# A change to a kernel

A Trainium2 kernel in raw Bass for eight cores. Each change is traced through the code before it is run; then its result is given, and at the end why.

## The inputs

From the reference program:

~~~python
kernel_name = 'mk_adj_ffn_d1_adj_r2_beff75'
_drawn_inputs = setup_inputs
def setup_inputs(seed: int=0):
    np.random.seed(seed)
    _w = jnp.asarray
    def _rec_inputs():
        import jax
        import jax.numpy as jnp
        _gk = jax.random.key(seed)
        x = -0.0002928 + 1 * jax.random.normal(jax.random.fold_in(_gk, 1), (4096, 256), jnp.float32)
        _a = jax.random.bernoulli(jax.random.fold_in(_gk, 2), 0.000488281, (4096, 4096))
        _a = jnp.logical_or(_a, jnp.swapaxes(_a, -1, -2))
        _a = jnp.logical_or(_a, jnp.eye(4096, dtype=bool))
        _af = _a.astype(jnp.float32)
        _af = _af * jax.random.uniform(jax.random.fold_in(_gk, 3), (4096, 4096), jnp.float32, 0.05, 5.41998)
        adj = _af
        return (x, adj)
    x, adj = _rec_inputs()
    def _L0_gnn_setup():
        import jax, jax.numpy as jnp
        import numpy as np
        N = 4096
        D = 256
        EPS = 1e-12
        key = jax.random.key(seed)
        k1, k2 = jax.random.split(key)
        cur = jax.random.normal(k1, (N, D), dtype=jnp.float32)
        incidence_m = jax.random.normal(k2, (N, N), dtype=jnp.float32)
        return {'cur': cur, 'incidence_m': incidence_m}
    _L0_gnn_all = _L0_gnn_setup()
    _L0_gnn_in = {k: v for k, v in _L0_gnn_all.items() if k in ()}
    del _L0_gnn_all
    def _L0_ffn_setup():
        import jax, jax.numpy as jnp
        import numpy as np
        MAX_THRESHOLD = 0.25
        B, S, D, E = (8, 2048, 256, 8)
        key = jax.random.key(seed)
        ks = jax.random.split(key, 5)
        scale = 1.0 / np.sqrt(D)
        return {'inputs': jax.random.normal(ks[0], (B, S, D), dtype=jnp.float32), 'W_gate': jax.random.normal(ks[1], (D, E), dtype=jnp.float32) * scale, 'b_gate': jnp.zeros((E,), dtype=jnp.float32), 'W_thr': jax.random.normal(ks[2], (D, 1), dtype=jnp.float32) * scale, 'b_thr': jnp.zeros((1,), dtype=jnp.float32), 'W_exp': jax.random.normal(ks[3], (E, D, D), dtype=jnp.float32) * scale, 'b_exp': jnp.zeros((E, D), dtype=jnp.float32)}
    _L0_ffn_all = _L0_ffn_setup()
    _L0_ffn_in = {k: v for k, v in _L0_ffn_all.items() if k in ('W_gate', 'b_gate', 'W_thr', 'b_thr', 'W_exp', 'b_exp')}
    del _L0_ffn_all
    return {'x': x, 'adj': adj, 'L0_ffn_W_gate': _L0_ffn_in['W_gate'], 'L0_ffn_b_gate': _L0_ffn_in['b_gate'], 'L0_ffn_W_thr': _L0_ffn_in['W_thr'], 'L0_ffn_b_thr': _L0_ffn_in['b_thr'], 'L0_ffn_W_exp': _L0_ffn_in['W_exp'], 'L0_ffn_b_exp': _L0_ffn_in['b_exp']}
def setup_inputs(seed=0):
    import zlib
    import numpy as np
    out = dict(_drawn_inputs(seed))
    spreads = {'L0_ffn_b_gate': (0.0, 0.1), 'L0_ffn_b_exp': (0.0, 0.1)}
    factors = {}
    for name, (base, spread) in spreads.items():
        noise = np.random.default_rng([zlib.crc32(name.encode()), seed]).standard_normal(out[name].shape)
        drawn = base * np.exp(spread * noise) if base else spread * noise
        out[name] = jnp.asarray(drawn.astype(out[name].dtype))
    for name, factor in factors.items():
        out[name] = (out[name] * factor).astype(out[name].dtype)
    return out
~~~

## The kernel

This version passes the check below. Parts that the changes do not touch are left out, as marked.

~~~python
from contextlib import ExitStack
import numpy as np
import concourse.bass as bass
import concourse.mybir as mybir
from concourse.bass_utils import run_bass_kernel_spmd
F32 = mybir.dt.float32
F32R = mybir.dt.float32r
BF16 = mybir.dt.bfloat16
ALU = mybir.AluOpType
ACT = mybir.ActivationFunctionType
AX = mybir.AxisListType
P = 128
CORES = 8
N = 4096
D = 256
E = 8
LN_EPS = 1e-5
NORM_EPS = 1e-12
MAX_THRESHOLD = 0.25
ROWS = N // CORES
G = ROWS // P
J = N // P
DH = D // P
ONES = 2
DX = D + ONES
NG = E + 1
NGP = NG + 1
PAIR = 2
PAIRS = E // PAIR
W_QUARTERS = 4
B_LOW = 32
B_ROWS = B_LOW + PAIRS
ROW_PAIR = 2
STAT = 3
SHARED = 3
JOINED = SHARED
CHUNK = 2
CHUNKS = J // CHUNK
WIDTH = CHUNK * SHARED * P
TILE = 1024
TILE_BLOCKS = TILE // P
TILES = J // TILE_BLOCKS
SIZE = [WIDTH] * CHUNKS + [TILE] * TILES
STEPS = len(SIZE)
FIRST_UNIT = [sum(SIZE[:s]) // P for s in range(STEPS + 1)]
RING = 24
ADJ_RING = 4
X_RING = 8
def place(s):
    first = FIRST_UNIT[s] % RING * P
    assert first + SIZE[s] <= RING * P
    return slice(first, first + SIZE[s])
def steps_over(s):
    return min(n for n in range(s + 1) if FIRST_UNIT[n] >= FIRST_UNIT[s + 1] - RING)
BATCHES = (tuple(range(SHARED)), (JOINED,))
EXPERTS = [(g, q) for batch in BATCHES for q in range(PAIRS) for g in batch]
LAST = len(EXPERTS) - 1
TILE_LOAD_AT = (1, 3, 5, 7)
OTHERS_LOAD_AT = 6
OWN_LOAD_AT = 10
W_LOAD_AT = (13, 15)
SIGNS_AT = (2, 4, 6, 7)
COUNT_JOINED_AT = 7
BOUND_JOINED_AT = 9
INVERSE_JOINED_AT = 11
DIAG_AT = 10
SPREAD_AT = 9
SCALE_MASK_AT = (11, 11, 13, 14)
JOIN_AT = (12, 12, 14, 15)
GATE_HIGH_AT = 8
GATE_LOW_AT = 8
B_HIGH_AT = 9
B_LOW_AT = 12
WARM_UP = 24
TURN_AT = (24, 28)
def build_program():
    nc = bass.Bass("TRN2", target_bir_lowering=False)
    x_all = nc.dram_tensor("x_all", [P, J // ROW_PAIR, D * ROW_PAIR], F32, kind="ExternalInput").ap()
    x_own = nc.dram_tensor("x_own", [P, G, D], F32, kind="ExternalInput").ap()
    adj_shared = nc.dram_tensor("adj_shared", [P, CHUNKS, WIDTH], F32, kind="ExternalInput").ap()
    adj_joined = nc.dram_tensor("adj_joined", [P, TILES, TILE], F32, kind="ExternalInput").ap()
    w_exp = nc.dram_tensor("w_exp", [P, DH, E * D], F32, kind="ExternalInput").ap()
    b_exp = nc.dram_tensor("b_exp", [PAIRS, PAIR * D], F32, kind="ExternalInput").ap()
    gate = nc.dram_tensor("gate", [P, DH, NG], F32, kind="ExternalInput").ap()
    gate_b = nc.dram_tensor("gate_b", [1, NG], F32, kind="ExternalInput").ap()
    out = nc.dram_tensor("out", [P, G, D], F32, kind="ExternalOutput").ap()
    with ExitStack() as ctx:
        def sb(name, shape, dt=F32):
            return ctx.enter_context(nc.sbuf_tensor(name, shape, dt))
        def sem(name):
            return ctx.enter_context(nc.semaphore(name))
# ... lines 92 to 95 left out
        xn_lo = sb("xn_lo", [P, J, D], F32R)
# ... lines 97 to 100 left out
        w_lo = sb("w_lo", [P, DH, E * D], F32R)
        scratch = sb("scratch", [P, J * P], BF16)
        idle_in = scratch[:, 0:512]
        signs = scratch
        mask_scaled = scratch[:, :].bitcast(F32)
        work = sb("work", [P, SHARED, D])
        b_in = work[:, :, :].rearrange("p g d -> p (g d)")[:, 0:PAIR * D]
        rows = b_in.rearrange("p (q i) -> p q i", q=PAIRS)
        b_parts = sb("b_parts", [P, PAIR * D], F32R)
        b_rows = sb("b_rows", [P, PAIRS, P], F32R)
        stats0 = sb("stats0", [P, J, STAT])
        rstd0 = sb("rstd0", [P, J])
        shift0 = sb("shift0", [P, J])
        ident = sb("ident", [P, P])
        ones = sb("ones", [P, P])
        ones_16 = sb("ones_16", [P, P], BF16)
# ... lines 117 to 120 left out
        x1 = sb("x1", [P, G, D])
# ... lines 122 to 140 left out
        minus_top = sb("minus_top", [P, G])
        expd = sb("expd", [P, G, NG])
        total = sb("total", [P, G])
        thr_bias = sb("thr_bias", [P, G])
        weight = sb("weight", [P, G, E])
        wsum = sb("wsum", [P, 3, G])
        weight_n = sb("weight_n", [P, G, E])
        bank = [ctx.enter_context(nc.psum_tensor(f"bank{k}", [P, 512], F32)) for k in range(8)]
        agg = [bank[0], bank[2], bank[4], bank[6]]
        agg_m = [bank[1], bank[3], bank[5]]
        idle_out = bank[7][:, :]
        sign_sum = bank[7][:, 0:ONES]
        inv_spread = bank[7][:, P:2 * P]
        turned = [bank[k][:, 0:D] for k in (7, 0, 1, 7)]
        gate_out = [bank[3][:, 0:SHARED * 2 * NGP], bank[7][:, D:D + 2 * NGP]]
        FFN_BANKS = (2, 4, 5, 0, 1, 3)
        LAST_BANK = 6
        x_landed = [sem(f"x_landed{k}") for k in range(CHUNKS)]
        adj_landed = [sem(f"adj_landed{s}") for s in range(STEPS)]
        w_landed = [sem(f"w_landed{q}") for q in range(W_QUARTERS)]
        own_landed = sem("own_landed")
        gate_landed = sem("gate_landed")
        gate_zeroed = sem("gate_zeroed")
        gate_b_landed = sem("gate_b_landed")
        b_landed = sem("b_landed")
# ... lines 166 to 183 left out
        joined = sem("joined")
        w_hi_ready = sem("w_hi_ready")
        w_lo_ready = sem("w_lo_ready")
        gate_hi_ready = sem("gate_hi_ready")
        gate_lo_ready = sem("gate_lo_ready")
        b_zeroed = sem("b_zeroed")
        rows_step = sem("rows_step")
        b_rows_ready = sem("b_rows_ready")
        b_hi_ready = sem("b_hi_ready")
        b_parts_ready = sem("b_parts_ready")
        bound_joined = sem("bound_joined")
        bounded = sem("bounded")
        inverse_joined = sem("inverse_joined")
        inverse_ready = sem("inverse_ready")
# ... lines 198 to 202 left out
        added = sem("added")
# ... lines 204 to 213 left out
        logits_ready = sem("logits_ready")
# ... lines 215 to 220 left out
        weights_ready = sem("weights_ready")
        experts_ready = sem("experts_ready")
        combined = sem("combined")
        CONSTS = 7
        DEV_STEPS = 4
        def blocks_of(k):
            return slice(k * CHUNK, (k + 1) * CHUNK)
        def arrived(s):
            return adj_in[:, s % ADJ_RING, :] if s < CHUNKS else adj_tile[:, s - CHUNKS, :]
        def x_landing(k):
            return x_in[:, k % X_RING, :]
        def x_chunk(k):
            return x_landing(k).rearrange("p (d t) -> p t d", t=ROW_PAIR)
        def groups_of(b):
            return slice(BATCHES[b][0], BATCHES[b][-1] + 1)
        def combined_by(n):
            return PAIR * (n + 1)
        def w_place(q):
            return x_in[:, 2 * q:2 * q + 2, :].rearrange("p k e -> p (k e)")
        def w_quarter(t, q):
            h, part = divmod(q, 2)
            return t[:, h, part * TILE:(part + 1) * TILE]
        block = ctx.enter_context(nc.Block())
        @block.sync
        def _(sp):
            def load_x(k):
                if k >= X_RING:
                    sp.wait_ge(xn_lo_ready, k - X_RING + 1)
                sp.dma_start(x_landing(k), x_all[:, k, :]).then_inc(x_landed[k], 16)
            def load_adj(k):
                if k >= ADJ_RING:
                    sp.wait_ge(adj_lo_ready, k - ADJ_RING + 1)
                    sp.wait_ge(mask_ready, k - ADJ_RING + 1)
                sp.dma_start(arrived(k), adj_shared[:, k, :]).then_inc(adj_landed[k], 16)
            def load_tile(i):
                sp.dma_start(arrived(CHUNKS + i), adj_joined[:, i, :]).then_inc(adj_landed[CHUNKS + i], 16)
            def load_w(q):
                sp.wait_ge(xn_lo_ready, CHUNKS - X_RING + 2 * q + 2)
                sp.dma_start(w_place(q), w_quarter(w_exp, q)).then_inc(w_landed[q], 16)
            load_x(0)
            for k in range(CHUNKS):
                if k + 1 < CHUNKS:
                    load_x(k + 1)
                load_adj(k)
                if k in TILE_LOAD_AT:
                    load_tile(TILE_LOAD_AT.index(k))
                if k in W_LOAD_AT:
                    load_w(W_LOAD_AT.index(k))
                if k == OTHERS_LOAD_AT:
                    sp.wait_ge(b_zeroed, 1)
                    for row in (0, B_LOW):
                        sp.dma_start(b_in[row:row + PAIRS, :], b_exp).then_inc(b_landed, 16)
                    sp.wait_ge(gate_zeroed, 1)
                    sp.dma_start(gate_raw[:, :, 0:NG], gate).then_inc(gate_landed, 16)
                    sp.dma_start(gate_bias[:, :], gate_b.to_broadcast([P, NG])).then_inc(gate_b_landed, 16)
                if k == OWN_LOAD_AT:
                    sp.dma_start(x1[:, :, :], x_own).then_inc(own_landed, 16)
            for q in range(len(W_LOAD_AT), W_QUARTERS):
                load_w(q)
            for g in range(G):
                sp.wait_ge(combined, combined_by(EXPERTS.index((g, PAIRS - 1))))
                sp.dma_start(out[:, g, :], x1[:, g, :]).then_inc(stored, 16)
            sp.wait_ge(stored, 16 * G)
        @block.gpsimd
        def _(pool):
            nc.gpsimd.memset(minus_half[:, :], -0.5).then_inc(const_step, 1)
            nc.gpsimd.memset(sign_bias[:, :], -2.0 ** -120).then_inc(const_step, 1)
            nc.gpsimd.memset(ones[:, :], 1.0).then_inc(const_step, 1)
            nc.gpsimd.memset(ones_16[:, :], 1.0).then_inc(const_step, 1)
            nc.gpsimd.memset(half_16[:, 0:ONES], 0.5).then_inc(const_step, 1)
            nc.gpsimd.memset(half_16[:, ONES:2 * ONES], N / 2 / P).then_inc(const_step, 1)
            nc.gpsimd.memset(xn_hi[:, :, D:DX].bitcast(F32), 1.0).then_inc(ones_ready, 1)
            nc.gpsimd.memset(ident[:, :], 0.0)
            nc.gpsimd.memset(gate_raw[:, :, :], 0.0).then_inc(gate_zeroed, 1)
            nc.gpsimd.memset(b_in, 0.0).then_inc(b_zeroed, 1)
            def deviations(k):
                b = blocks_of(k)
                done = DEV_STEPS * k
                pool.wait_ge(stats0_done, k + 1)
                nc.gpsimd.tensor_scalar(rstd0[:, b], stats0[:, b, 2], 1 / D, LN_EPS, ALU.mult, ALU.add).then_inc(dev0_step, 1)
                nc.gpsimd.tensor_scalar(shift0[:, b], stats0[:, b, 1], -1.0, 0.0, ALU.mult, ALU.add).then_inc(dev0_step, 1)
                pool.wait_ge(dev0_step, done + 2)
                nc.gpsimd.tensor_tensor(rstd0[:, b], rstd0[:, b], minus_half[:, b], ALU.pow).then_inc(dev0_step, 1)
                pool.wait_ge(dev0_step, done + 3)
                nc.gpsimd.tensor_tensor(shift0[:, b], shift0[:, b], rstd0[:, b], ALU.mult).then_inc(dev0_step, 1)
            def b_low():
                part = b_parts[B_LOW:B_ROWS, :]
                pool.wait_ge(b_hi_ready, 1)
                pool.wait_ge(dev0_step, DEV_STEPS * (B_LOW_AT + 1))
                nc.gpsimd.tensor_tensor(part, b_in[B_LOW:B_ROWS, :], part.bitcast(F32), ALU.subtract).then_inc(b_parts_ready, 1)
                pool.wait_ge(b_parts_ready, 1)
            def pick_rows():
                pool.wait_ge(b_parts_ready, 1)
                nc.gpsimd.memset(rows, 0.0).then_inc(rows_step, 1)
                for i, row in enumerate((0, B_LOW)):
                    pool.wait_ge(rows_step, i + 1)
                    nc.gpsimd.affine_select(out=rows, in_=rows, compare_op=ALU.not_equal, fill=1.0, base=-row,
                                            pattern=[[-1, PAIRS], [0, P]], channel_multiplier=1).then_inc(rows_step, 1)
            def inverse_norms(groups):
                return nc.gpsimd.tensor_tensor(inv_norm[:, groups], count_least[:, groups],
                                               minus_half[:, 0:groups.stop - groups.start], ALU.pow)
            def inverse_deviation(g):
                pool.wait_ge(var_ready, g + 1)
                nc.gpsimd.tensor_scalar(rstd[:, g:g + 1], mean_var[:, g, 1:2], LN_EPS, None, ALU.add).then_inc(eps_added, 1)
                pool.wait_ge(eps_added, g + 1)
                nc.gpsimd.tensor_tensor(rstd[:, g:g + 1], rstd[:, g:g + 1], minus_half[:, 0:1], ALU.pow).then_inc(rstd_ready, 1)
            for k in range(CHUNKS):
                deviations(k)
                if k == 4:
                    nc.gpsimd.affine_select(out=ident[:, :], in_=ident[:, :], compare_op=ALU.not_equal, fill=1.0, base=0,
                                            pattern=[[-1, P]], channel_multiplier=1).then_inc(const_step, 1)
                if k == INVERSE_JOINED_AT:
                    pool.wait_ge(bound_joined, 1)
                    inverse_norms(slice(JOINED, G)).then_inc(inverse_joined, 1)
                if k == B_LOW_AT:
                    b_low()
            pick_rows()
            pool.wait_ge(bounded, SHARED)
            inverse_norms(groups_of(0)).then_inc(inverse_ready, 1)
            for g in range(G):
                inverse_deviation(g)
        @block.scalar
        def _(act):
            def high(s):
                if s < CHUNKS:
                    act.wait_ge(adj_landed[s], 16)
                else:
                    act.wait_ge(joined, s - CHUNKS + 1)
                if steps_over(s):
                    act.wait_ge(step_done, steps_over(s))
                nc.scalar.activation(adj_hi[:, place(s)], arrived(s), ACT.Copy).then_inc(adj_hi_ready, 1)
            def normalise_x(k):
                act.wait_ge(dev0_step, DEV_STEPS * (k + 1))
                for t in range(CHUNK):
                    j = k * CHUNK + t
                    part = x_chunk(k)[:, t, :]
                    nc.scalar.activation(part, part, ACT.Identity, bias=shift0[:, j:j + 1], scale=rstd0[:, j:j + 1]
                                         ).then_inc(xn_ready, 1)
                act.wait_ge(xn_ready, (k + 1) * CHUNK)
                nc.scalar.activation(xn_hi[:, blocks_of(k), 0:D], x_chunk(k), ACT.Copy).then_inc(xn_hi_ready, 1)
            def signs_of(i):
                act.wait_ge(adj_landed[CHUNKS + i], 16)
                if i == 0:
                    act.wait_ge(step_done, 1)
                nc.scalar.activation(signs[:, i * TILE:(i + 1) * TILE], arrived(CHUNKS + i), ACT.Sign,
                                     bias=sign_bias[:, 0:1], scale=2.0 ** 100).then_inc(signs_ready, 1)
            def gate_high():
                act.wait_ge(gate_landed, 16)
                nc.scalar.activation(gate_hi, gate_raw[:, :, :], ACT.Copy).then_inc(gate_hi_ready, 1)
            def b_high():
                act.wait_ge(b_landed, 32)
                nc.scalar.activation(b_parts[:, :], b_in, ACT.Copy).then_inc(b_hi_ready, 1)
            def pair_rows():
                act.wait_ge(rows_step, 3)
                nc.scalar.activation(b_rows[:, :, :], rows, ACT.Copy).then_inc(b_rows_ready, 1)
            def w_high(q):
                act.wait_ge(w_landed[q], 16)
                nc.scalar.activation(w_quarter(w_hi, q), w_place(q), ACT.Copy).then_inc(w_hi_ready, 1)
            def turn_high(g):
                act.wait_ge(x2_turned, g + 1)
                nc.scalar.activation(x2_hi[:, g, :], turned[g], ACT.Copy).then_inc(x2_hi_ready, 1)
            def exponents(b):
                act.wait_ge(top_ready, b + 1)
                for g in BATCHES[b]:
                    nc.scalar.activation(expd[:, g, 0:E], logits[:, g, 0:E], ACT.Exp, bias=minus_top[:, g:g + 1],
                                         accum_out=total[:, g:g + 1])
                nc.scalar.activation(expd[:, groups_of(b), E:NG], logits[:, groups_of(b), E:NG], ACT.Tanh, scale=-0.5
                                     ).then_inc(exp_ready, 1)
            def choose(b):
                act.wait_ge(bias_ready, b + 1)
                for g in BATCHES[b]:
                    nc.scalar.activation(weight[:, g, :], expd[:, g, 0:E], ACT.Relu, bias=thr_bias[:, g:g + 1],
                                         scale=2 / MAX_THRESHOLD, accum_out=wsum[:, 0, g:g + 1]).then_inc(chosen, 1)
            act.wait_ge(const_step, 2)
            nc.scalar.activation(table_out[:, :], sign_bias[:, :], ACT.Exp)
            high(0)
            for k in range(CHUNKS):
                normalise_x(k)
                if k + 1 < CHUNKS:
                    high(k + 1)
# ... lines 401 to 403 left out
                    gate_high()
                if k == B_HIGH_AT:
                    b_high()
            w_high(0)
            w_high(1)
            high(CHUNKS)
            pair_rows()
            w_high(2)
            high(CHUNKS + 1)
            w_high(3)
            high(CHUNKS + 2)
            high(CHUNKS + 3)
            for g in BATCHES[0]:
                turn_high(g)
            exponents(0)
            choose(0)
            turn_high(JOINED)
            exponents(1)
            choose(1)
        @block.vector
        def _(dve):
            def statistics_x(k):
                dve.wait_ge(x_landed[k], 16)
                pair = stats0[:, blocks_of(k), :].rearrange("p t i -> p (t i)")
                nc.vector.bn_stats(pair, x_landing(k)).then_inc(stats0_done, 1)
            def low_x(k):
                dve.wait_ge(xn_hi_ready, k + 1)
                nc.vector.tensor_tensor(xn_lo[:, blocks_of(k), :], x_chunk(k), xn_hi[:, blocks_of(k), 0:D].bitcast(F32),
                                        ALU.subtract).then_inc(xn_lo_ready, 1)
            def masks(k):
                dve.wait_ge(adj_landed[k], 16)
                if steps_over(k):
                    dve.wait_ge(step_done, steps_over(k))
                nc.vector.tensor_scalar(mask[:, place(k)], arrived(k), 0.0, None, ALU.is_gt).then_inc(mask_ready, 1)
            def low(s):
                dve.wait_ge(adj_hi_ready, s + 1)
# ... lines 440 to 443 left out
            def bound_joined_count():
                dve.wait_ge(sign_sum_ready, 1)
                nc.vector.tensor_scalar(count_least[:, JOINED:G], sign_sum[:, 0:1], NORM_EPS ** 2, None, ALU.max
                                        ).then_inc(bound_joined, 1)
            def diagonal():
                dve.wait_ge(const_step, CONSTS)
                dve.wait_ge(inverse_joined, 1)
                nc.vector.tensor_scalar(inv_diag[:, :], ident[:, :], inv_norm[:, JOINED:G], None, ALU.mult
                                        ).then_inc(diag_ready, 1)
            def blocks(t):
                return t.rearrange("p (b r) -> p b r", r=P)
            def scaled(i):
                return mask_scaled[:, i % 2 * TILE:(i % 2 + 1) * TILE]
# ... lines 457 to 463 left out
            def join(i):
                dve.wait_ge(mask_scaled_ready, i + 1)
                nc.vector.tensor_tensor(arrived(CHUNKS + i), arrived(CHUNKS + i), scaled(i), ALU.add).then_inc(joined, 1)
            def w_low(q):
                dve.wait_ge(w_hi_ready, q + 1)
                nc.vector.tensor_tensor(w_quarter(w_lo, q), w_place(q), w_quarter(w_hi, q).bitcast(F32), ALU.subtract
                                        ).then_inc(w_lo_ready, 1)
            def gate_low():
                dve.wait_ge(gate_hi_ready, 1)
                nc.vector.tensor_tensor(gate_lo, gate_raw[:, :, :], gate_hi.bitcast(F32), ALU.subtract
                                        ).then_inc(gate_lo_ready, 1)
            def bound_counts():
                dve.wait_ge(step_done, CHUNKS)
                for g in BATCHES[0]:
                    nc.vector.tensor_scalar(count_least[:, g:g + 1], agg_m[g][:, D:D + 1], NORM_EPS ** 2, None, ALU.max
                                            ).then_inc(bounded, 1)
            def counts():
                for g in BATCHES[0]:
                    nc.vector.tensor_copy(count[:, g:g + 1], agg_m[g][:, D:D + 1]).then_inc(counted, 1)
# ... lines 483 to 495 left out
            def inverse_degree_joined():
                dve.wait_ge(step_done, STEPS)
                nc.vector.reciprocal(inv_degree[:, JOINED:G], agg[JOINED][:, D:D + 1]).then_inc(inv_degree_ready, 1)
# ... lines 499 to 503 left out
            def add_masked(g):
                dve.wait_ge(masked_scale_ready, 1)
                dve.wait_ge(added_first, g + 1)
                nc.vector.scalar_tensor_tensor(x1[:, g, :], agg_m[g][:, 0:D], masked_scale[:, g:g + 1], x1[:, g, :],
                                               ALU.mult, ALU.add).then_inc(added, 1)
            def add_joined():
                dve.wait_ge(inv_degree_ready, 2)
                nc.vector.scalar_tensor_tensor(x1[:, JOINED, :], agg[JOINED][:, 0:D], inv_degree[:, JOINED:G],
                                               x1[:, JOINED, :], ALU.mult, ALU.add).then_inc(added, 1)
            def statistics(g):
                dve.wait_ge(added, g + 1)
                nc.vector.bn_stats(stats[:, g, :], x1[:, g, :]).then_inc(stats_ready, 1)
            def variance(g):
                dve.wait_ge(stats_ready, g + 1)
                nc.vector.bn_aggr(mean_var[:, g, :], stats[:, g, :]).then_inc(var_ready, 1)
            def normalise(g):
                dve.wait_ge(rstd_ready, g + 1)
                if g == 0:
                    dve.wait_ge(b_rows_ready, 1)
                if g == JOINED:
                    dve.wait_ge(x2_turned, 1)
                nc.vector.tensor_scalar(work[:, g % SHARED, :], x1[:, g, :], mean_var[:, g, 0:1], rstd[:, g:g + 1],
                                        ALU.subtract, ALU.mult).then_inc(xn2_ready, 1)
            def turn_low(g):
                dve.wait_ge(x2_hi_ready, g + 1)
                nc.vector.tensor_tensor(x2_lo[:, g, :], turned[g], x2_hi[:, g, :].bitcast(F32), ALU.subtract
                                        ).then_inc(x2_lo_ready, 1)
            def top(b):
                groups, n = groups_of(b), len(BATCHES[b])
                if b == 0:
                    dve.wait_ge(gate_b_landed, 16)
                dve.wait_ge(gate_ready, b + 1)
                products = gate_out[b].rearrange("p (g e) -> p g e", g=n)
                nc.vector.tensor_tensor(logits_lo[:, groups, :], products[:, :, NGP:NGP + NG],
                                        gate_bias[:, :].unsqueeze(1).to_broadcast([P, n, NG]), ALU.add
                                        ).then_inc(logits_lo_ready, 1)
                dve.wait_ge(logits_lo_ready, b + 1)
                nc.vector.tensor_tensor(logits[:, groups, :], products[:, :, 0:NG], logits_lo[:, groups, :], ALU.add
                                        ).then_inc(logits_ready, 1)
                dve.wait_ge(logits_ready, b + 1)
                nc.vector.tensor_reduce(minus_top[:, groups], logits[:, groups, 0:E], AX.X, ALU.max, negate=True
                                        ).then_inc(top_ready, 1)
            def thresholds(b):
                groups = groups_of(b)
                dve.wait_ge(exp_ready, b + 1)
                nc.vector.scalar_tensor_tensor(thr_bias[:, groups], expd[:, groups, E], 1.0, total[:, groups],
                                               ALU.subtract, ALU.mult).then_inc(bias_ready, 1)
            def weights(b):
                groups = groups_of(b)
                dve.wait_ge(chosen, groups.stop)
                nc.vector.scalar_tensor_tensor(wsum[:, 1, groups], wsum[:, 0, groups], 0.0, wsum[:, 0, groups],
                                               ALU.is_equal, ALU.add).then_inc(guarded, 1)
                dve.wait_ge(guarded, b + 1)
                nc.vector.reciprocal(wsum[:, 2, groups], wsum[:, 1, groups]).then_inc(inv_wsum_ready, 1)
                dve.wait_ge(inv_wsum_ready, b + 1)
                for g in BATCHES[b]:
                    nc.vector.tensor_scalar(weight_n[:, g, :], weight[:, g, :], wsum[:, 2, g:g + 1], None, ALU.mult
                                            ).then_inc(weights_ready, 1)
            def combine(n):
                g, q = EXPERTS[n]
                dve.wait_ge(weights_ready, g + 1)
                for i in range(PAIR):
                    e = q * PAIR + i
                    products = bank[FFN_BANKS[n % len(FFN_BANKS)]][:, i * D:(i + 1) * D]
                    if n == LAST:
                        products = bank[LAST_BANK if i else FFN_BANKS[n % len(FFN_BANKS)]][:, 0:D]
                        dve.wait_ge(experts_ready, n + i + 1)
                    elif i == 0:
                        dve.wait_ge(experts_ready, n + 1)
                    if i:
                        dve.wait_ge(combined, PAIR * n + 1)
                    elif (g, q - 1) in EXPERTS:
                        dve.wait_ge(combined, combined_by(EXPERTS.index((g, q - 1))))
                    nc.vector.scalar_tensor_tensor(x1[:, g, :], products, weight_n[:, g, e:e + 1], x1[:, g, :],
                                                   ALU.mult, ALU.add).then_inc(combined, 1)
            nc.vector.memset(idle_in, 0.0).then_inc(idle_zeroed, 1)
            statistics_x(0)
            statistics_x(1)
            for k in range(CHUNKS):
                masks(k)
# ... lines 584 to 633 left out
            top(0)
            normalise(JOINED)
            thresholds(0)
            weights(0)
            combine(0)
            turn_low(JOINED)
            for n in range(1, 4):
                combine(n)
            top(1)
            combine(4)
            thresholds(1)
            combine(5)
            weights(1)
            for n in range(6, len(EXPERTS)):
                combine(n)
        @block.tensor
        def _(pe):
            def multiply_tile(s, j, at, g):
                a_hi, a_lo, m = (t[:, place(s).start + at:place(s).start + at + P] for t in (adj_hi, adj_lo, mask))
                x_hi, x_lo = xn_hi[:, j, :], xn_lo[:, j, :]
                start, stop = j == 0, j == J - 1
                nc.tensor.matmul(agg[g][:, 0:DX], a_hi, x_hi, start=start, stop=False)
                nc.tensor.matmul(agg[g][:, 0:D], a_hi, x_lo, start=False, stop=False)
                mm = nc.tensor.matmul(agg[g][:, 0:DX], a_lo, x_hi, start=False, stop=stop)
                if g != JOINED:
                    nc.tensor.matmul(agg_m[g][:, 0:DX], m, x_hi, start=start, stop=False)
                    mm = nc.tensor.matmul(agg_m[g][:, 0:D], m, x_lo, start=False, stop=stop)
                if at + P == SIZE[s]:
                    mm.then_inc(step_done, 1)
            def count_signs():
                pe.wait_ge(signs_ready, TILES)
# ... lines 665 to 669 left out
            def spread():
                pe.wait_ge(bound_joined, 1)
                pe.wait_ge(diag_ready, 1)
                nc.tensor.matmul(inv_spread, ones[:, :], inv_diag[:, :], start=True, stop=True).then_inc(spread_ready, 1)
            def turn(g):
                pe.wait_ge(xn2_ready, g + 1)
                if g == 0:
                    pe.wait_ge(joined, TILES)
                elif g == 1:
                    pe.wait_ge(added, 1)
                elif g == JOINED:
                    pe.wait_ge(x2_lo_ready, 1)
                for h in range(DH):
                    mm = nc.tensor.transpose(turned[g][:, h * P:(h + 1) * P], work[:, g % SHARED, h * P:(h + 1) * P], ident[:, :])
                mm.then_inc(x2_turned, 1)
            def gates(b):
                if b == 0:
                    pe.wait_ge(gate_lo_ready, 1)
                    pe.wait_ge(added, 2)
                pe.wait_ge(x2_lo_ready, groups_of(b).stop)
                for k, g in enumerate(BATCHES[b]):
                    at = k * 2 * NGP
                    for h in range(DH):
                        x_hi, x_lo = (t[:, g, h * P:(h + 1) * P] for t in (x2_hi, x2_lo))
                        nc.tensor.matmul(gate_out[b][:, at:at + 2 * NGP], x_hi, gate_parts[:, h, :], start=(h == 0), stop=False)
                        mm = nc.tensor.matmul(gate_out[b][:, at:at + NGP], x_lo, gate_hi[:, h, :],
                                              start=False, stop=(h == DH - 1))
                mm.then_inc(gate_ready, 1)
            def multiply(o, g, at):
                q, first = divmod(at.start, PAIR * D)
                nc.tensor.matmul(o, b_rows[:, q, :], b_parts[:, first:first + at.stop - at.start], start=True, stop=False)
                parts = [(a, w, h) for h in range(DH) for a, w in ((x2_lo, w_hi), (x2_hi, w_lo), (x2_hi, w_hi))]
                for i, (a, w, h) in enumerate(parts):
                    mm = nc.tensor.matmul(o, a[:, g, h * P:(h + 1) * P], w[:, h, at], start=False, stop=(i == len(parts) - 1))
                return mm
            def experts(n):
                g, q = EXPERTS[n]
                if n == 0:
                    pe.wait_ge(b_rows_ready, 1)
                    pe.wait_ge(b_parts_ready, 1)
                    pe.wait_ge(w_lo_ready, W_QUARTERS)
                    pe.wait_ge(added, SHARED)
                pe.wait_ge(x2_lo_ready, g + 1)
                ring = len(FFN_BANKS)
                o = bank[FFN_BANKS[n % ring]]
                if n >= ring:
                    pe.wait_ge(combined, combined_by(n - ring))
                elif o is bank[0]:
                    pe.wait_ge(x2_lo_ready, 2)
                elif o is bank[1]:
                    pe.wait_ge(x2_lo_ready, 3)
                elif o is bank[3]:
                    pe.wait_ge(logits_ready, 1)
                if n < LAST:
                    multiply(o[:, :], g, slice(q * PAIR * D, (q + 1) * PAIR * D)).then_inc(experts_ready, 1)
                    return
                e = q * PAIR
                multiply(o[:, 0:D], g, slice(e * D, (e + 1) * D)).then_inc(experts_ready, 1)
                pe.wait_ge(added, G)
                multiply(bank[LAST_BANK][:, 0:D], g, slice((e + 1) * D, (e + 2) * D)).then_inc(experts_ready, 1)
            pe.wait_ge(idle_zeroed, 1)
            for _ in range(WARM_UP):
                nc.tensor.matmul(idle_out, idle_in[:, 0:P], idle_in, start=True, stop=True)
            pe.wait_ge(ones_ready, 1)
            for k in range(CHUNKS):
                pe.wait_ge(mask_ready, k + 1)
                pe.wait_ge(adj_lo_ready, k + 1)
                pe.wait_ge(xn_lo_ready, k + 1)
                for t in range(CHUNK):
                    for g in range(SHARED):
                        multiply_tile(k, k * CHUNK + t, (t * SHARED + g) * P, g)
                if k == COUNT_JOINED_AT:
                    pe.wait_ge(const_step, CONSTS - 1)
                    count_signs()
                if k == SPREAD_AT:
                    spread()
            for j in range(J):
# ... lines 747 to 750 left out
                if j in TURN_AT:
                    if j == TURN_AT[0]:
                        pe.wait_ge(const_step, CONSTS)
                    turn(TURN_AT.index(j))
            for g in range(len(TURN_AT), SHARED):
                turn(g)
            for n in range(len(EXPERTS)):
                experts(n)
                if n == 0:
                    gates(0)
                if n == 2:
                    turn(JOINED)
                if n == 4:
                    gates(1)
    return nc
def kernel(x, adj, L0_ffn_W_gate, L0_ffn_b_gate, L0_ffn_W_thr, L0_ffn_b_thr, L0_ffn_W_exp, L0_ffn_b_exp):
    x, adj = np.asarray(x), np.asarray(adj)
    w_exp = np.asarray(L0_ffn_W_exp)
    x_all = x.reshape(P, J // ROW_PAIR, ROW_PAIR, D).transpose(0, 1, 3, 2)
    x_all = np.ascontiguousarray(x_all.reshape(P, J // ROW_PAIR, D * ROW_PAIR))
    gate = np.concatenate([np.asarray(L0_ffn_W_gate), np.asarray(L0_ffn_W_thr)], axis=1)
    shared = {
        "x_all": x_all,
        "w_exp": np.ascontiguousarray(w_exp.reshape(E, DH, P, D).transpose(2, 1, 0, 3).reshape(P, DH, E * D)),
        "b_exp": np.asarray(L0_ffn_b_exp).reshape(PAIRS, PAIR * D),
        "gate": np.ascontiguousarray(gate.reshape(DH, P, NG).transpose(1, 0, 2)),
        "gate_b": np.concatenate([np.asarray(L0_ffn_b_gate), np.asarray(L0_ffn_b_thr)]).reshape(1, NG),
    }
    maps = []
    for core in range(CORES):
        own = slice(core * ROWS, (core + 1) * ROWS)
        turned = adj[own].reshape(P, G, P, J).transpose(2, 3, 1, 0)
        maps.append(shared | {
            "x_own": np.ascontiguousarray(x[own].reshape(P, G, D)),
            "adj_shared": np.ascontiguousarray(turned[:, :, :SHARED].reshape(P, CHUNKS, WIDTH)),
            "adj_joined": np.ascontiguousarray(turned[:, :, JOINED].reshape(P, TILES, TILE)),
        })
    results = run_bass_kernel_spmd(build_program(), maps, core_ids=list(range(CORES))).results
    return np.concatenate([r["out"].reshape(ROWS, D) for r in results])
~~~

## The check

Each version is built for the chip and then run in the instruction-level simulator with its race detector on. The run must end, and the outputs must be finite and agree with the reference within bounds. A version can fail by a data race, a semaphore race, a deadlock, NaN or inf, wrong values, a read of memory that it has not written, or a refusal by the build. The simulator fills memory that was never written with NaN and refuses most reads of bytes that still belong to an earlier tile.

## Change 1, to the kernel above

~~~diff
--- before.py
+++ after.py
@@ -28,8 +28,7 @@
 PAIR = 2
 PAIRS = E // PAIR
 W_QUARTERS = 4
-B_LOW = 32
-B_ROWS = B_LOW + PAIRS
+PART_ROWS = (0, 32, 64)
 ROW_PAIR = 2
 STAT = 3
 SHARED = 3
@@ -73,6 +72,7 @@
 B_LOW_AT = 12
 WARM_UP = 24
 TURN_AT = (24, 28)
+BIAS_AFTER = (1, 1, 1, 0)
 def build_program():
     nc = bass.Bass("TRN2", target_bir_lowering=False)
     x_all = nc.dram_tensor("x_all", [P, J // ROW_PAIR, D * ROW_PAIR], F32, kind="ExternalInput").ap()
@@ -80,7 +80,7 @@
     adj_shared = nc.dram_tensor("adj_shared", [P, CHUNKS, WIDTH], F32, kind="ExternalInput").ap()
     adj_joined = nc.dram_tensor("adj_joined", [P, TILES, TILE], F32, kind="ExternalInput").ap()
     w_exp = nc.dram_tensor("w_exp", [P, DH, E * D], F32, kind="ExternalInput").ap()
-    b_exp = nc.dram_tensor("b_exp", [PAIRS, PAIR * D], F32, kind="ExternalInput").ap()
+    b_exp = nc.dram_tensor("b_exp", [E, D], F32, kind="ExternalInput").ap()
     gate = nc.dram_tensor("gate", [P, DH, NG], F32, kind="ExternalInput").ap()
     gate_b = nc.dram_tensor("gate_b", [1, NG], F32, kind="ExternalInput").ap()
     out = nc.dram_tensor("out", [P, G, D], F32, kind="ExternalOutput").ap()
@@ -104,10 +104,8 @@
         signs = scratch
         mask_scaled = scratch[:, :].bitcast(F32)
         work = sb("work", [P, SHARED, D])
-        b_in = work[:, :, :].rearrange("p g d -> p (g d)")[:, 0:PAIR * D]
-        rows = b_in.rearrange("p (q i) -> p q i", q=PAIRS)
-        b_parts = sb("b_parts", [P, PAIR * D], F32R)
-        b_rows = sb("b_rows", [P, PAIRS, P], F32R)
+        b_in = work[:, 0, :]
+        b_parts = sb("b_parts", [P, D], F32R)
         stats0 = sb("stats0", [P, J, STAT])
         rstd0 = sb("rstd0", [P, J])
         shift0 = sb("shift0", [P, J])
@@ -144,7 +142,8 @@
         thr_bias = sb("thr_bias", [P, G])
         weight = sb("weight", [P, G, E])
         wsum = sb("wsum", [P, 3, G])
-        weight_n = sb("weight_n", [P, G, E])
+        weight_n = sb("weight_n", [P, G, P])
+        weight_turned = xn_lo[:, 0:G * P // D, :].rearrange("p j d -> p (j d)").rearrange("p (g i) -> p g i", i=P)
         bank = [ctx.enter_context(nc.psum_tensor(f"bank{k}", [P, 512], F32)) for k in range(8)]
         agg = [bank[0], bank[2], bank[4], bank[6]]
         agg_m = [bank[1], bank[3], bank[5]]
@@ -153,7 +152,9 @@
         inv_spread = bank[7][:, P:2 * P]
         turned = [bank[k][:, 0:D] for k in (7, 0, 1, 7)]
         gate_out = [bank[3][:, 0:SHARED * 2 * NGP], bank[7][:, D:D + 2 * NGP]]
-        FFN_BANKS = (2, 4, 5, 0, 1, 3)
+        weight_out = [bank[6][:, k * P:(k + 1) * P] for k in range(G)]
+        bias_out = [bank[k][:, at:at + D] for k, at in ((3, 0), (3, D), (7, 0), (7, D))]
+        FFN_BANKS = (2, 4, 5, 0, 1)
         LAST_BANK = 6
         x_landed = [sem(f"x_landed{k}") for k in range(CHUNKS)]
         adj_landed = [sem(f"adj_landed{s}") for s in range(STEPS)]
@@ -187,8 +188,12 @@
         gate_hi_ready = sem("gate_hi_ready")
         gate_lo_ready = sem("gate_lo_ready")
         b_zeroed = sem("b_zeroed")
-        rows_step = sem("rows_step")
-        b_rows_ready = sem("b_rows_ready")
+        weights_zeroed = sem("weights_zeroed")
+        weight_turned_once = sem("weight_turned_once")
+        weight_hi_ready = sem("weight_hi_ready")
+        weight_lo_ready = sem("weight_lo_ready")
+        bias_out_ready = sem("bias_out_ready")
+        bias_added = sem("bias_added")
         b_hi_ready = sem("b_hi_ready")
         b_parts_ready = sem("b_parts_ready")
         bound_joined = sem("bound_joined")
@@ -268,8 +273,8 @@
                     load_w(W_LOAD_AT.index(k))
                 if k == OTHERS_LOAD_AT:
                     sp.wait_ge(b_zeroed, 1)
-                    for row in (0, B_LOW):
-                        sp.dma_start(b_in[row:row + PAIRS, :], b_exp).then_inc(b_landed, 16)
+                    for row in PART_ROWS:
+                        sp.dma_start(b_in[row:row + E, :], b_exp).then_inc(b_landed, 16)
                     sp.wait_ge(gate_zeroed, 1)
                     sp.dma_start(gate_raw[:, :, 0:NG], gate).then_inc(gate_landed, 16)
                     sp.dma_start(gate_bias[:, :], gate_b.to_broadcast([P, NG])).then_inc(gate_b_landed, 16)
@@ -293,6 +298,7 @@
             nc.gpsimd.memset(ident[:, :], 0.0)
             nc.gpsimd.memset(gate_raw[:, :, :], 0.0).then_inc(gate_zeroed, 1)
             nc.gpsimd.memset(b_in, 0.0).then_inc(b_zeroed, 1)
+            nc.gpsimd.memset(weight_n[:, :, :], 0.0).then_inc(weights_zeroed, 1)
             def deviations(k):
                 b = blocks_of(k)
                 done = DEV_STEPS * k
@@ -304,18 +310,12 @@
                 pool.wait_ge(dev0_step, done + 3)
                 nc.gpsimd.tensor_tensor(shift0[:, b], shift0[:, b], rstd0[:, b], ALU.mult).then_inc(dev0_step, 1)
             def b_low():
-                part = b_parts[B_LOW:B_ROWS, :]
+                low_rows = slice(PART_ROWS[1], PART_ROWS[1] + E)
+                part = b_parts[low_rows, :]
                 pool.wait_ge(b_hi_ready, 1)
                 pool.wait_ge(dev0_step, DEV_STEPS * (B_LOW_AT + 1))
-                nc.gpsimd.tensor_tensor(part, b_in[B_LOW:B_ROWS, :], part.bitcast(F32), ALU.subtract).then_inc(b_parts_ready, 1)
+                nc.gpsimd.tensor_tensor(part, b_in[low_rows, :], part.bitcast(F32), ALU.subtract).then_inc(b_parts_ready, 1)
                 pool.wait_ge(b_parts_ready, 1)
-            def pick_rows():
-                pool.wait_ge(b_parts_ready, 1)
-                nc.gpsimd.memset(rows, 0.0).then_inc(rows_step, 1)
-                for i, row in enumerate((0, B_LOW)):
-                    pool.wait_ge(rows_step, i + 1)
-                    nc.gpsimd.affine_select(out=rows, in_=rows, compare_op=ALU.not_equal, fill=1.0, base=-row,
-                                            pattern=[[-1, PAIRS], [0, P]], channel_multiplier=1).then_inc(rows_step, 1)
             def inverse_norms(groups):
                 return nc.gpsimd.tensor_tensor(inv_norm[:, groups], count_least[:, groups],
                                                minus_half[:, 0:groups.stop - groups.start], ALU.pow)
@@ -334,7 +334,6 @@
                     inverse_norms(slice(JOINED, G)).then_inc(inverse_joined, 1)
                 if k == B_LOW_AT:
                     b_low()
-            pick_rows()
             pool.wait_ge(bounded, SHARED)
             inverse_norms(groups_of(0)).then_inc(inverse_ready, 1)
             for g in range(G):
@@ -368,11 +367,8 @@
                 act.wait_ge(gate_landed, 16)
                 nc.scalar.activation(gate_hi, gate_raw[:, :, :], ACT.Copy).then_inc(gate_hi_ready, 1)
             def b_high():
-                act.wait_ge(b_landed, 32)
+                act.wait_ge(b_landed, 16 * len(PART_ROWS))
                 nc.scalar.activation(b_parts[:, :], b_in, ACT.Copy).then_inc(b_hi_ready, 1)
-            def pair_rows():
-                act.wait_ge(rows_step, 3)
-                nc.scalar.activation(b_rows[:, :, :], rows, ACT.Copy).then_inc(b_rows_ready, 1)
             def w_high(q):
                 act.wait_ge(w_landed[q], 16)
                 nc.scalar.activation(w_quarter(w_hi, q), w_place(q), ACT.Copy).then_inc(w_hi_ready, 1)
@@ -391,6 +387,12 @@
                 for g in BATCHES[b]:
                     nc.scalar.activation(weight[:, g, :], expd[:, g, 0:E], ACT.Relu, bias=thr_bias[:, g:g + 1],
                                          scale=2 / MAX_THRESHOLD, accum_out=wsum[:, 0, g:g + 1]).then_inc(chosen, 1)
+            def weight_high(b):
+                act.wait_ge(weight_turned_once, groups_of(b).stop)
+                first, n = BATCHES[b][0], len(BATCHES[b])
+                nc.scalar.activation(weight_turned[:, groups_of(b), :],
+                                     bank[6][:, first * P:(first + n) * P].rearrange("p (g i) -> p g i", g=n), ACT.Copy
+                                     ).then_inc(weight_hi_ready, 1)
             act.wait_ge(const_step, 2)
             nc.scalar.activation(table_out[:, :], sign_bias[:, :], ACT.Exp)
             high(0)
@@ -407,7 +409,6 @@
             w_high(0)
             w_high(1)
             high(CHUNKS)
-            pair_rows()
             w_high(2)
             high(CHUNKS + 1)
             w_high(3)
@@ -418,8 +419,10 @@
             exponents(0)
             choose(0)
             turn_high(JOINED)
+            weight_high(0)
             exponents(1)
             choose(1)
+            weight_high(1)
         @block.vector
         def _(dve):
             def statistics_x(k):
@@ -519,7 +522,7 @@
             def normalise(g):
                 dve.wait_ge(rstd_ready, g + 1)
                 if g == 0:
-                    dve.wait_ge(b_rows_ready, 1)
+                    dve.wait_ge(b_parts_ready, 1)
                 if g == JOINED:
                     dve.wait_ge(x2_turned, 1)
                 nc.vector.tensor_scalar(work[:, g % SHARED, :], x1[:, g, :], mean_var[:, g, 0:1], rstd[:, g:g + 1],
@@ -556,9 +559,23 @@
                 dve.wait_ge(guarded, b + 1)
                 nc.vector.reciprocal(wsum[:, 2, groups], wsum[:, 1, groups]).then_inc(inv_wsum_ready, 1)
                 dve.wait_ge(inv_wsum_ready, b + 1)
+                if b == 0:
+                    dve.wait_ge(weights_zeroed, 1)
                 for g in BATCHES[b]:
-                    nc.vector.tensor_scalar(weight_n[:, g, :], weight[:, g, :], wsum[:, 2, g:g + 1], None, ALU.mult
-                                            ).then_inc(weights_ready, 1)
+                    copies = weight_n[:, g, 0:32 * len(PART_ROWS)].rearrange("p (c i) -> p c i", i=32)[:, :, 0:E]
+                    nc.vector.tensor_scalar(copies, weight[:, g, :].unsqueeze(1).to_broadcast([P, len(PART_ROWS), E]),
+                                            wsum[:, 2, g:g + 1], None, ALU.mult).then_inc(weights_ready, 1)
+            def weight_low(b):
+                dve.wait_ge(weight_hi_ready, b + 1)
+                low_rows = slice(PART_ROWS[2], PART_ROWS[2] + E)
+                first, n = BATCHES[b][0], len(BATCHES[b])
+                part = weight_turned[low_rows, groups_of(b), :]
+                nc.vector.tensor_tensor(part, bank[6][low_rows, first * P:(first + n) * P].rearrange("p (g i) -> p g i", g=n),
+                                        part.bitcast(F32), ALU.subtract).then_inc(weight_lo_ready, 1)
+            def add_bias(g):
+                dve.wait_ge(bias_out_ready, SHARED if g < SHARED else G)
+                dve.wait_ge(combined, combined_by(EXPERTS.index((g, BIAS_AFTER[g]))))
+                nc.vector.tensor_tensor(x1[:, g, :], bias_out[g], x1[:, g, :], ALU.add).then_inc(bias_added, 1)
             def combine(n):
                 g, q = EXPERTS[n]
                 dve.wait_ge(weights_ready, g + 1)
@@ -574,6 +591,8 @@
                         dve.wait_ge(combined, PAIR * n + 1)
                     elif (g, q - 1) in EXPERTS:
                         dve.wait_ge(combined, combined_by(EXPERTS.index((g, q - 1))))
+                        if q == BIAS_AFTER[g] + 1:
+                            dve.wait_ge(bias_added, g + 1)
                     nc.vector.scalar_tensor_tensor(x1[:, g, :], products, weight_n[:, g, e:e + 1], x1[:, g, :],
                                                    ALU.mult, ALU.add).then_inc(combined, 1)
             nc.vector.memset(idle_in, 0.0).then_inc(idle_zeroed, 1)
@@ -637,15 +656,23 @@
             weights(0)
             combine(0)
             turn_low(JOINED)
-            for n in range(1, 4):
-                combine(n)
+            combine(1)
+            weight_low(0)
+            combine(2)
+            combine(3)
             top(1)
             combine(4)
             thresholds(1)
             combine(5)
             weights(1)
+            for g in BATCHES[0]:
+                add_bias(g)
             for n in range(6, len(EXPERTS)):
                 combine(n)
+                if n == 8:
+                    weight_low(1)
+                if n == EXPERTS.index((JOINED, BIAS_AFTER[JOINED])):
+                    add_bias(JOINED)
         @block.tensor
         def _(pe):
             def multiply_tile(s, j, at, g):
@@ -695,18 +722,31 @@
                         mm = nc.tensor.matmul(gate_out[b][:, at:at + NGP], x_lo, gate_hi[:, h, :],
                                               start=False, stop=(h == DH - 1))
                 mm.then_inc(gate_ready, 1)
+            def turn_weights(b):
+                pe.wait_ge(weights_ready, groups_of(b).stop)
+                if b == 0:
+                    pe.wait_ge(added, G)
+                else:
+                    pe.wait_ge(weight_lo_ready, b)
+                for g in BATCHES[b]:
+                    nc.tensor.transpose(weight_out[g], weight_n[:, g, :], ident[:, :]).then_inc(weight_turned_once, 1)
+            def biases(b):
+                pe.wait_ge(weight_lo_ready, b + 1)
+                pe.wait_ge(b_parts_ready, 1)
+                pe.wait_ge(logits_ready, 2)
+                if b == 1:
+                    pe.wait_ge(bias_added, SHARED)
+                for g in BATCHES[b]:
+                    nc.tensor.matmul(bias_out[g], weight_turned[:, g, :], b_parts[:, :], start=True, stop=True
+                                     ).then_inc(bias_out_ready, 1)
             def multiply(o, g, at):
-                q, first = divmod(at.start, PAIR * D)
-                nc.tensor.matmul(o, b_rows[:, q, :], b_parts[:, first:first + at.stop - at.start], start=True, stop=False)
                 parts = [(a, w, h) for h in range(DH) for a, w in ((x2_lo, w_hi), (x2_hi, w_lo), (x2_hi, w_hi))]
                 for i, (a, w, h) in enumerate(parts):
-                    mm = nc.tensor.matmul(o, a[:, g, h * P:(h + 1) * P], w[:, h, at], start=False, stop=(i == len(parts) - 1))
+                    mm = nc.tensor.matmul(o, a[:, g, h * P:(h + 1) * P], w[:, h, at], start=(i == 0), stop=(i == len(parts) - 1))
                 return mm
             def experts(n):
                 g, q = EXPERTS[n]
                 if n == 0:
-                    pe.wait_ge(b_rows_ready, 1)
-                    pe.wait_ge(b_parts_ready, 1)
                     pe.wait_ge(w_lo_ready, W_QUARTERS)
                     pe.wait_ge(added, SHARED)
                 pe.wait_ge(x2_lo_ready, g + 1)
@@ -718,14 +758,12 @@
                     pe.wait_ge(x2_lo_ready, 2)
                 elif o is bank[1]:
                     pe.wait_ge(x2_lo_ready, 3)
-                elif o is bank[3]:
-                    pe.wait_ge(logits_ready, 1)
                 if n < LAST:
                     multiply(o[:, :], g, slice(q * PAIR * D, (q + 1) * PAIR * D)).then_inc(experts_ready, 1)
                     return
                 e = q * PAIR
                 multiply(o[:, 0:D], g, slice(e * D, (e + 1) * D)).then_inc(experts_ready, 1)
-                pe.wait_ge(added, G)
+                pe.wait_ge(weight_lo_ready, len(BATCHES))
                 multiply(bank[LAST_BANK][:, 0:D], g, slice((e + 1) * D, (e + 2) * D)).then_inc(experts_ready, 1)
             pe.wait_ge(idle_zeroed, 1)
             for _ in range(WARM_UP):
@@ -761,7 +799,14 @@
                 if n == 2:
                     turn(JOINED)
                 if n == 4:
+                    turn_weights(0)
                     gates(1)
+                if n == 6:
+                    biases(0)
+                if n == 8:
+                    turn_weights(1)
+                if n == 10:
+                    biases(1)
     return nc
 def kernel(x, adj, L0_ffn_W_gate, L0_ffn_b_gate, L0_ffn_W_thr, L0_ffn_b_thr, L0_ffn_W_exp, L0_ffn_b_exp):
     x, adj = np.asarray(x), np.asarray(adj)
@@ -772,7 +817,7 @@
     shared = {
         "x_all": x_all,
         "w_exp": np.ascontiguousarray(w_exp.reshape(E, DH, P, D).transpose(2, 1, 0, 3).reshape(P, DH, E * D)),
-        "b_exp": np.asarray(L0_ffn_b_exp).reshape(PAIRS, PAIR * D),
+        "b_exp": np.asarray(L0_ffn_b_exp),
         "gate": np.ascontiguousarray(gate.reshape(DH, P, NG).transpose(1, 0, 2)),
         "gate_b": np.concatenate([np.asarray(L0_ffn_b_gate), np.asarray(L0_ffn_b_thr)]).reshape(1, NG),
     }
~~~

### Trace

1. The diff, in order.
   - Constants: `PART_ROWS` = (0, 32, 64) replaces `B_LOW`/`B_ROWS`; `BIAS_AFTER` = (1, 1, 1, 0).
   - `b_exp` becomes [8, 256]; `b_in` is `work[:, 0, :]`; `b_parts` is [P, 256]; `rows` and `b_rows` go.
   - `weight_n` grows to [P, 4, 128]; `weight_turned` lies over `xn_lo` blocks 0 and 1.
   - `weight_out` is in bank 6, `bias_out` in banks 3 and 7; `FFN_BANKS` drops bank 3.
   - Semaphores: two go, six come.
   - Sync: three bias loads. Pool: a `weight_n` memset, `b_low` rows 32..39, no `pick_rows`. ACT: `b_high` waits 48, no `pair_rows`, new `weight_high`.
   - DVE: `normalise(0)` wait, three copies in `weights`, `weight_low`, `add_bias`, a wait in `combine`, new call order.
   - PE: `turn_weights`, `biases`, no bias product in `multiply`, changed waits in `experts`, new calls. Host: `b_exp` unreshaped.

2. Space. `b_parts` loses 1024 bytes, `b_rows` 2048, and `weight_n` gains 2048 − 128 = 1920. The net is −1152 bytes per partition. Four more semaphores on roughly a hundred stay under the 256 on the core, of which some are reserved.

3. Bias input. The memset of `b_in` covers all 128 partitions by 256 columns and increments `b_zeroed`. Three DMAs write rows 0..7, 32..39, 64..71, reaching 48 on `b_landed`; `b_high` waits for 48, the full total, so no partial count is used. `b_low` replaces rows 32..39 by b − hi after `b_hi_ready`. Both its inputs start at partition 32. `b_parts` then holds hi, low, hi, and zeros elsewhere.

4. Removed blocks and the memory of `work`. Does `normalise(0)` overwrite `b_in` too early? It waits `b_parts_ready` 1, which follows `b_low`, which follows `b_hi_ready`, so both readers are finished. `work` slots 1 and 2 no longer hold bias data. All printed waits on `rows_step` and `b_rows_ready` went with the removed code. PE's removed `b_parts_ready` wait reappears in `biases`.

5. `weights`. `copies` is columns 0..95 split as 3 × 32, taking 0:8 of each, shape [P, 3, 8]; the input is `weight` broadcast to the same shape. Columns outside are zero by Pool, and `weights_zeroed` is waited at b = 0. `combine` still reads columns 0..7, so its scalars are unchanged. After the transpose, weights sit on partitions 0..7, 32..39, 64..71, matching step 3.

6. Bank 6 at `turn_weights(0)`. Its earlier contents are `agg[JOINED]`, read by `inverse_degree_joined` and `add_joined`. The wait `added` ≥ 4 covers both, because `add_joined` waits `inv_degree_ready` 2. Where that call stands is in omitted DVE lines, but `normalise(JOINED)` is printed before `weights(0)` and needs `rstd_ready` 4, hence `added` 4, so the wait cannot be circular. The identity was awaited with `const_step` 7 before the first `turn`.

7. Overlay on `xn_lo`. Can ACT write blocks 0 and 1 while aggregation matmuls still read them? `weight_high(0)` waits `weight_turned_once` 3, from transposes issued after every aggregation matmul; the Trainium skill's TensorE page says matmuls complete in program order. Moreover `added` 4 depends on `step_done` STEPS. Nothing reads the old `xn_lo` afterwards. The rearrangement is 2 × 256 = 512 = 4 × 128 contiguous elements.

8. Reads of bank 6. ACT reads columns 0:384 after count 3. DVE `weight_low(0)` reads partitions 64..71 after `weight_hi_ready` 1. PE writes columns 384:512 only after `weight_lo_ready` 1. At the end, `experts(15)` waits `weight_lo_ready` 2 before using bank 6. PE, ACT and DVE are serialised in that bank throughout. `weight_low` has one PSUM and one SBUF input, both starting at 64, output F32R; its result is w − hi on rows 64..71.

9. Product: w_hi·b_hi + w_hi·b_lo + w_lo·b_hi, with contraction over 128 rows whose others are written zeros. The host's [E, D] order matches expert e in column e. It is the old sum taken out of the expert products, weighted by the same normalised weights.

10. Bias banks. `biases(0)` writes bank 3 columns 0:256 and 256:512, and bank 7 columns 0:256. Does that overwrite gate results? `logits_ready` 2 follows both `top(0)` and `top(1)` reads. Bank 7's turned group 3 was read before `x2_lo_ready` 4, which `gates(1)` awaited. A second `start=True` in bank 3 clears bits, not data, as the skill's PSUM page says, and neither group accumulates further. `biases(1)` writes bank 7 columns 256:512 after `bias_added` 3, so DVE's reads of bank 7 are over; `add_bias(3)` waits `bias_out_ready` 4.

11. Expert ring with 5 banks (2, 4, 5, 0, 1). n = 0 waits `added` 3; n = 3 and 4 keep the bank 0 and bank 1 waits; n = 5 waits `combined` 2; n = 9 waits 10; n = 15 uses bank 2 and waits `combined_by(10)` = 22. `combine` uses the same modulus. In `multiply` the first of six matmuls now starts, over the whole of `o`.

12. Deadlock, first stretch. DVE after `combine(1)` blocks in `weight_low(0)`. PE must get past `experts(4)`: no `combined` wait exists for n ≤ 4, `turn(JOINED)` needs `xn2_ready` 4 and `gates(0)` needs the first groups' low parts, all issued by DVE earlier. ACT has `turn_high(JOINED)` first, fed by `turn(JOINED)`. `weights_ready` 3 is already issued. It moves on. `gates(1)` needs `x2_lo_ready` 4, from `turn_low(JOINED)` before the block. Then `top(1)`, `exponents(1)`, `thresholds(1)`, `choose(1)` and `weights(1)` follow in turn.

13. Middle and last stretch. `add_bias(0)` needs PE past `experts(6)`, which waits `combined` 4; `experts(5)` waits 2; DVE has issued 12, and `logits_ready` is 2. `turn_weights(1)` follows `experts(8)`, which waits `combined` 8; `weights_ready` 4 is issued before the biases. DVE's `weight_low(1)` follows `combine(8)`, which needs that same `experts(8)`. `biases(1)` after `experts(10)` waits `bias_added` 3, already issued; DVE needs it only after `combine(12)`. No cycle appears.

14. Order on `x1`. For g = 0, 1, 2 `add_bias` waits `combined` 8, 10, 12; combines 6, 7, 8 have q = 2 and wait `bias_added` 1, 2, 3. For g = 3, `add_bias` waits 26, after combine 12, and combine 13 waits 4. The stores follow each q = 3 combine, so the bias write lies inside the chain.

15. The omitted parts (`count_signs`, `low`, `scale_mask` and others) are unchanged and touch none of the new names visible here. The riskiest new access is ACT's write over `xn_lo`, closed by `act.wait_ge(weight_turned_once, groups_of(b).stop)` behind `pe.wait_ge(added, G)`. No fault was found; the forecast is that the version passes.

Verdict before the run: it passes the check (chance of passing: 88 in 100).

### Result

The version passed the check. It also gave the right result on a Trainium2 chip.

## Why change 1 passed

A near version failed with a data race:

~~~text
PsumBankConflict: PSUM bank conflict (core 0): DVE READ(bank3) and the earlier PE WRITE(bank3) both use PSUM bank 3, partitions 0-31, and nothing orders them: the earlier instruction is PE instruction #705 and engine DVE is only synchronized with PE instructions through #704.
Prior Instruction I-1684 :  PE Matmult out=[dt.float32@bank3_set+256:[[512, 128], [1, 256]]] in=[dt.float32r@b_parts_set:[[256, 128], [1, 256]], dt.float32r@xn_lo_set+128:[[8192, 128], [1, 128]]] start_tensor_calc=True stop_tensor_calc=True tile_size=(128, 128) tile_position=(0, 0)  update:S[bias_out_ready]++1
[cut]
~~~

From that version to this one:

~~~diff
--- before.py
+++ after.py
@@ -574,5 +574,5 @@
                                         part.bitcast(F32), ALU.subtract).then_inc(weight_lo_ready, 1)
             def add_bias(g):
-                dve.wait_ge(bias_out_ready, g + 1)
+                dve.wait_ge(bias_out_ready, SHARED if g < SHARED else G)
                 dve.wait_ge(combined, combined_by(EXPERTS.index((g, BIAS_AFTER[g]))))
                 nc.vector.tensor_tensor(x1[:, g, :], bias_out[g], x1[:, g, :], ALU.add).then_inc(bias_added, 1)
~~~

The new product is most fragile in bank 3. `bias_out` puts group 0 at columns 0:256 and group 1 at columns 256:512 of that bank. `biases(0)` issues three matmuls, each adding 1 to `bias_out_ready`, while `add_bias(0)` reads bank 3 on the Vector engine. The columns are disjoint, but the Trainium skill's PSUM page says that two engines must not use the same bank and quadrant at once, whatever columns they touch.

The line `dve.wait_ge(bias_out_ready, SHARED if g < SHARED else G)` makes every shared group wait for 3. Both writes to bank 3, and group 2's write to bank 7, are then complete before the first read. Bank 7's next write waits for `bias_added` 3, and `add_bias(JOINED)` waits for 4.

The near version waited for `g + 1`, so group 0 needed only count 1. Its message names PE instruction #705 writing `bank3_set+256`, with the engine synchronised only through #704. That is group 1's matmul left unordered against the read of bank 3 in `add_bias(0)`; `add_bias(1)` already waited for count 2, which covers that matmul. The passing line differs in that wait alone. The deciding rule is in both the skill page and the message. This version gave the right result on the chip; the near version on a chip is not run.

The trace in hindsight. The forecast was right, but the trace did not examine the place that mattered most. Step 10 covers bank 3 for overwritten gate results and for the bits cleared by a second `start=True`. It never asks whether `add_bias(0)` can read bank 3 while group 1's matmul writes it, nor quotes the wait for `SHARED`; step 15 ranks the write over `xn_lo` as riskiest instead. Recounted, the waits in steps 11, 13 and 14 hold: 22 for the last expert, 8, 10, 12 and 26 for the biases. One remark in step 4 is inexact: the old `b_in` took 512 columns, which are slots 0 and 1 of `work`, so slot 2 never held bias data; nothing rests on it. Step 2's semaphore total of "roughly a hundred" is a guess, since some declarations are left out; the build settles it. The pass also bears out the ring and deadlock conclusions of steps 11 to 13.

To carry over. When several matmul outputs are packed into one PSUM bank and another engine reads them one by one, check that the first read waits for the last write to that bank, not just for its own columns, or that each later write waits for the reads before it.
